# A change to a kernel

A Trainium2 kernel in raw Bass. Each change is traced through the code before it is run; then its result is given, and at the end why.

## The inputs

From the reference program:

~~~python
kernel_name = 'mk_lm_tower_d1_tok_ids512_r4_daef56'
~~~

The reference program's inputs, by name, type and shape:

~~~text
x: int32 [16, 256]
fside_BS_position: float32 [16, 256]
L0_tok_embeddings: float32 [3072, 128]
L0_tok_centers: float32 [3072]
L0_tok_log_variances: float32 [3072]
L0_attn_W_DQ: float32 [128, 64]
L0_attn_W_UQ: float32 [64, 256]
L0_attn_W_QR: float32 [64, 256]
L0_attn_W_DKV: float32 [128, 128]
L0_attn_W_UK: float32 [128, 64]
L0_attn_W_UV: float32 [128, 128]
L0_attn_W_KR: float32 [128, 64]
L0_attn_W_VR: float32 [128, 512]
L0_attn_W_O: float32 [512, 128]
L0_attn_q_ln_w: float32 [64]
L0_attn_kv_ln_w: float32 [128]
L0_attn_q_head_norm_w: float32 [64]
L0_attn_k_head_norm_w: float32 [64]
L0_ffn_w1: float32 [64, 128, 256]
L0_ffn_b1: float32 [64, 256]
L0_ffn_w2: float32 [64, 256, 128]
L0_ffn_b2: float32 [64, 128]
L0_ffn_router_w: float32 [128, 64]
L0_ffn_router_b: float32 [64]
~~~

## The kernel

This version passes the check below. Parts that the changes do not touch are left out, as marked.

~~~python
from contextlib import ExitStack
from dataclasses import dataclass
import numpy as np
import concourse.bass as bass
from concourse import mybir
F32 = mybir.dt.float32
F32R = mybir.dt.float32r
I32 = mybir.dt.int32
ACT = mybir.ActivationFunctionType
ALU = mybir.AluOpType
AX = mybir.AxisListType
P = 128
BATCH, SEQ, DIM = 16, 256, 128
TOKENS = BATCH * SEQ
# ... lines 15 to 19 left out
HEADS, KV, HD, DN, DR = 8, 2, 64, 32, 32
GROUP = HEADS // KV
LQ, LKV = 64, 128
EXPERTS, HIDDEN, ACTIVE = 64, 256, 42
# ... lines 24 to 28 left out
GT = 512
GROUPS = 4
SWEEP_TOKENS = GROUPS * GT
SWEEPS = TOKENS // SWEEP_TOKENS
WRING = 4
SPLIT_EARLY = 2
PARTS = 2
BLOCKS = 24
# ... lines 37 to 47 left out
LOW_AT, MIDDLE_AT, HIGH_AT = 34816, 53760, 135680
def after(eng, sem, value):
    if not isinstance(value, int) or value > 0:
        eng.wait_ge(sem, value)
def hold(eng, sem, value):
    eng.wait_ge(sem, value)
    if not isinstance(value, int):
        eng.nop(nofuse=True)
def chain(eng, sem, done):
    count = [done]
    def mark(instruction):
        instruction.then_inc(sem, 1)
        count[0] = count[0] + 1
    def settle():
        hold(eng, sem, count[0])
# ... lines 63 to 66 left out
def chained(eng, sem, done):
    return chain(eng, sem, done)[2]
def repeat(eng, step, n, body=2):
    for t in range(body):
        step(t, t)
    with eng.Fori(1, n // body) as i:
        for b in range(body):
            step(i * body + b, b)
# ... lines 75 to 81 stand in the diff
    with ExitStack() as whole:
        scattered = whole.enter_context(nc.semaphore("scattered"))
        rows_back = [whole.enter_context(nc.semaphore(f"rows_back{q}")) for q in range(TILES // QUAD)]
        def keep(name, shape, dt=F32):
            return whole.enter_context(nc.sbuf_tensor(name, shape, dt))
        h = keep("h", [P, TILES, DIM])
        ident = keep("ident", [P, P])
        ones_row = keep("ones_row", [1, P])
        mv = keep("mv", [P, TILES, 2])
        rstd = keep("rstd", [P, TILES])
        ones = keep("ones", [P, P])
        with ExitStack() as attention:
            def part(name, shape, dt=F32):
                return attention.enter_context(nc.sbuf_tensor(name, shape, dt))
# ... lines 96 to 117 left out
            with ExitStack() as tower:
                flag = tower.enter_context(nc.sbuf_tensor("flag", [1, 1], I32))
                e = embed_buffers(nc, tower)
                npos = tower.enter_context(nc.sbuf_tensor("npos", [P, TILES], F32))
# ... lines 122 to 128 left out
            with ExitStack() as mid:
# ... lines 130 to 136 left out
                neg_max = mid.enter_context(nc.sbuf_tensor("neg_max", [P, 4, HEADS], F32))
                rowsum = mid.enter_context(nc.sbuf_tensor("rowsum", [P, 4, HEADS], F32))
                rinv = mid.enter_context(nc.sbuf_tensor("rinv", [P, 4, HEADS], F32))
                rms_ready = mid.enter_context(nc.semaphore("rms_ready"))
                res_added = mid.enter_context(nc.semaphore("res_added"))
                tile_copied = mid.enter_context(nc.semaphore("tile_copied"))
                low = Place(nc, LOW_AT)
# ... lines 144 to 159 stand in the diff
                router, qk_normed, y_ready, mv_copied = attend(
# ... lines 161 to 167 stand in the diff
    def load(to, source):
        sp.dma_start(to, source).then_inc(loaded, 16)
        issued.append(to)
    issued = []
    half = DR // 2
    load(w["latent"][:, C_Q:C_KV], w_dq)
    load(w["latent"][:, C_KV:C_KR], w_dkv)
# ... lines 175 to 180 left out
    for g in range(KV):
# ... lines 182 to 184 left out
        rows = slice(g * HD, (g + 1) * HD)
# ... lines 186 to 193 left out
        at = slice(c * half, (c + 1) * half)
# ... lines 195 to 197 left out
def embed_buffers(nc, ctx):
    def sb(name, shape):
        return ctx.enter_context(nc.sbuf_tensor(name, shape, F32))
# ... lines 201 to 205 left out
def embed_by_block(nc, tok, pos, centers, logvar, emb, e, ident, ones, ones_row, causal, npos, wsum, rsum, source, flag,
# ... lines 207 to 210 left out
    with ExitStack() as ctx:
        def sb(name, shape, dt=F32):
            return ctx.enter_context(nc.sbuf_tensor("b_" + name, shape, dt))
        def sem(name):
            handle = ctx.enter_context(nc.semaphore("b_" + name))
            numbers.append(handle.num)
            return handle
# ... lines 218 to 241 left out
        slot = sb("slot", [P, TILES])
# ... lines 243 to 258 left out
        ps_b = ctx.enter_context(nc.psum_tensor("b_ps_b", [P, 512], F32))
# ... lines 260 to 293 left out
        def load_flag(eng, name):
            eng.wait_ge(flag_ready, 1)
            flag_of[name] = eng.value_load(flag[0:1, 0:1], min_val=0, max_val=P)
        block = ctx.enter_context(nc.Block(name="by_block"))
# ... lines 298 to 301 left out
        def _(sp):
# ... lines 303 to 309 left out
            sp.dma_start(by_slot[0:SPILL, :].rearrange("(s p) d -> p s d", p=P),
                         zeros[:].unsqueeze(1).broadcast_to([P, SLOT_TILES, P])).then_inc(cleared, 16)
# ... lines 312 to 328 left out
        def _(pool):
            pool.memset(ident[:], 0.0).then_inc(consts, 1)
# ... lines 331 to 357 left out
        def _(act):
            act.wait_ge(blocks_in, 32)
            act.activation(block_exp[:], blocks[:, 1, :], ACT.Exp, scale=-1.0).then_inc(block_expd, 1)
            def squares(q):
# ... lines 362 to 364 left out
                for k in range(QUAD):
                    t = q * QUAD + k
                    last = act.activation(square[:, q % 2, k, :], of_tile(q, k)[:, 0:P], ACT.Square,
                                          bias=npos[:, t:t + 1])
# ... lines 369 to 378 left out
            for i in range(LOADS):
# ... lines 380 to 382 left out
                act.activation(gauss_t[:, i % 2], ps_g[:, i % 2, :], ACT.Copy).then_inc(copied, 1)
            load_flag(act, "act")
        @block.vector
        def _(dve):
# ... lines 387 to 398 left out
            dve.scalar_tensor_tensor(out=abs_rows[:], in0=tok_f[:], scalar=CHR_JUMP, in1=pos_rows[:],
                                     op0=ALU.mult, op1=ALU.add).then_inc(abs_ready, 1)
# ... lines 401 to 414 left out
            dve.tensor_reduce(counts[:], own[:], AX.X, ALU.add).then_inc(counted, 1)
# ... lines 416 to 435 left out
            for q in range(QUADS):
                b, tiles = q % 2, range(QUAD)
# ... lines 438 to 469 left out
            low, high, weakest = (over_tiles(ps_b[:, edges_at][:, k * BLOCKS:(k + 1) * BLOCKS]) for k in range(3))
# ... lines 471 to 546 left out
def embed_general(nc, e, h, ident, npos, wsum_out, rsum_out, source, mixed_rows, stored, flag_of, spent):
    RING = 4
    PC = CHUNKS // PARTS
    cent, neg_prec, table = (e[k] for k in ("cent", "neg_prec", "table"))
    with ExitStack() as ctx:
        def sb(name, shape, dt=F32):
            return ctx.enter_context(nc.sbuf_tensor("g_" + name, shape, dt))
        def sem(name):
            return ctx.enter_context(nc.semaphore("g_" + name))
# ... lines 556 to 562 left out
        ps_t = [ctx.enter_context(nc.psum_tensor(f"g_ps_t{k}", [P, PC, P], F32)) for k in range(PARTS)]
        ps_h = ctx.enter_context(nc.psum_tensor("g_ps_h", [P, 2, 512], F32))
# ... lines 565 to 577 left out
        block = ctx.enter_context(nc.Block(name="g_embed"))
# ... lines 579 to 584 left out
        def _(act):
# ... lines 586 to 598 left out
            def step(t, r):
                copy_out(t - 3, 0)
                square(t, r)
                copy_out(t - 3, 1)
                exponential(t - 1, (r - 1) % RING)
# ... lines 604 to 613 left out
        def _(pool):
            def step(t, r):
                pool.wait_ge(squared, t + 1)
                pool.tensor_tensor(z[:, r, :], z[:, r, :], neg_prec[:], ALU.mult).then_inc(z_ready, 1)
# ... lines 618 to 624 left out
        def _(dve):
# ... lines 626 to 637 left out
            def step(t, r):
                if in_range(t, TILES):
                    select(t, r)
                done, ro = t - 3, (r - 3) % RING
                if in_range(done, TILES):
                    link = chained(dve, fin_step, done)
                    link(dve.reciprocal(rsum[:, ro:ro + 1], wsum[:, ro:ro + 1]))
                    dve.wait_ge(product, (done + 1) * PARTS)
                    dve.tensor_scalar(h[:, done, :], ps_h[:, ro % 2, 0:DIM], rsum[:, ro:ro + 1], None, ALU.mult
                                      ).then_inc(tile_done, 1)
                if not isinstance(t, int) or t >= 3:
                    hold(dve, tile_done, t - 2)
# ... lines 650 to 659 left out
        def _(pe):
# ... lines 661 to 677 left out
            def step(t, r):
                for k in range(PARTS):
                    turn(t, r, k)
                    multiply(t - 1, (r - 1) % 2, k)
# ... lines 682 to 685 left out
def front(nc, block, signals, h, ident, ones, w, w_loaded, wsum, rsum, source, mixed_rows, stored, rows_back, qk, v_all,
          rms, rms_ready, res_added, tile_copied):
    QUADS = TILES // QUAD
    ORDER = (0, 2, 1, 3)
    SLOTS_OF = 3
# ... lines 691 to 698 left out
    with ExitStack() as ctx:
        def sb(name, shape, dt=F32):
            return ctx.enter_context(nc.sbuf_tensor("p_" + name, shape, dt))
        def sem(name):
            return signals.enter_context(nc.semaphore("p_" + name))
# ... lines 704 to 709 left out
        rstd = sb("rstd", [P, 2, QUAD])
# ... lines 711 to 800 left out
        def _(act):
# ... lines 802 to 829 left out
            def copy_tile(n):
                if in_range(n, TILES):
# ... lines 832 to 841 left out
                    act.activation(v_all[:, t, :], ps_rkv[:, b, RES_COLS:RES_COLS + KV_COLS][:, V_AT], ACT.Copy,
                                   scale=rms_of).then_inc(tile_copied, 1)
# ... lines 844 to 958 left out
        def _(pe):
# ... lines 960 to 994 left out
            def pair(n):
                if in_range(n, TILES):
# ... lines 997 to 1001 left out
                    for m in range(2):
                        k = ORDER[(n + m) % QUAD]
                        rows = slice(m * LQ, (m + 1) * LQ)
                        pe.matmul(ps_q[:, (n + m) % SLOTS_OF, :], cq_t[rows, b, k % 2 * P:(k % 2 + 1) * P],
                                  w["q"][rows].rearrange("k j g d -> k (j g d)"), start=True, stop=True)
                    for m in range(2):
                        k, slot = ORDER[(n + m) % QUAD], (n + m) % SLOTS_OF
# ... lines 1009 to 1029 left out
def attend(nc, block, signals, h, ident, causal, w_out, k_scale, qk, v_all, rms, rms_ready, res_added, tile_copied, qkn, v_s, q_t,
# ... lines 1031 to 1033 left out
    with ExitStack() as ctx:
        def sb(name, shape, dt=F32):
            return ctx.enter_context(nc.sbuf_tensor(name, shape, dt))
        def sem(name):
            return signals.enter_context(nc.semaphore(name))
# ... lines 1039 to 1049 left out
        router = make_router(banks_s[0:2], banks_s[2:4], banks_p)
# ... lines 1051 to 1067 left out
        y_added = sem("y_added")
# ... lines 1069 to 1083 left out
        def _(act):
# ... lines 1085 to 1094 left out
            def exps(u, r, heads_of):
                if in_range(u, UNITS):
# ... lines 1097 to 1099 left out
                    for n in heads_of:
                        last = act.activation(sm[:, r, n, 0:keys], sm[:, r, n, 0:keys], ACT.Exp,
                                              bias=neg_max[:, r, n:n + 1], accum_out=rowsum[:, r, n:n + 1])
                    if HEADS - 1 in heads_of:
                        last.then_inc(exp_done, 1)
            def copy_mv(u):
                if in_range(u, UNITS):
                    act.wait_ge(mv_ready, u + 4)
                    act.activation(mv[:, bass.ds(u, 4), :], mv_ring[:], ACT.Copy).then_inc(mv_copied, 1)
            def step(u, r):
                if r == 1:
                    copy_mv(u - 9)
                if isinstance(u, int) and u == UNITS + 3:
                    router.first_exps(act, 0)
                copy_p(u - 4, r, 0)
                copy_k(u + 1, (r + 1) % 4)
                exps(u - 2, (r - 2) % 4, range(FIRST_EXPS, HEADS))
                if isinstance(u, int) and u == UNITS + 3:
                    router.copy_x(act, 1)
                if r % 2:
                    copy_p(u - 4, r, 1)
                exps(u - 1, (r - 1) % 4, range(0, FIRST_EXPS))
                if isinstance(u, int) and u == 0:
                    last_head_roots(act)
                if isinstance(u, int) and u == UNITS + 1:
                    router.root(act, 0)
                    router.norm(act, 0)
                    router.warm_exp(act)
                if isinstance(u, int) and u == UNITS + 2:
                    router.copy_x(act, 0)
                    router.norm(act, 1)
                if isinstance(u, int) and u == UNITS + 3:
                    router.second_exps(act, 0)
                    router.norm(act, 2)
# ... lines 1134 to 1143 left out
        def _(pool):
# ... lines 1145 to 1162 left out
            def step(u, r):
                norm_qk(u + 2, (r + 2) % 4)
                copy_v(u - 3, (r - 3) % 4)
                norm_p(u - 3, (r - 3) % 4)
# ... lines 1167 to 1171 left out
        def _(dve):
# ... lines 1173 to 1180 left out
            def add_y(u):
                if in_range(u, UNITS):
                    dve.wait_ge(y_ready, u + 1)
                    dve.tensor_tensor(h[:, u, :], h[:, u, :], ps_qy[:, 0, :], ALU.add).then_inc(y_added, 1)
# ... lines 1185 to 1206 left out
            def statistics(u, slot):
                if in_range(u, UNITS):
# ... lines 1209 to 1215 left out
                    dve.bn_aggr(mv_ring[:, slot, :], stats[:]).then_inc(mv_ready, 1)
            def step(u, r):
                copy_o(u - 5)
                if isinstance(u, int) and u == UNITS + 3:
                    router.maximum(dve, 0)
                    router.probabilities(dve, 0)
                    router.choose(dve, 0)
                    router.maximum(dve, 1)
                if isinstance(u, int) and u == UNITS + 4:
                    router.probabilities(dve, 1)
                    router.choose(dve, 1)
                copy_q(u, r)
                maximum(u - 1, (r - 1) % 4)
                copy_far(u, r)
                mask(u, r)
                invert(u - 2, (r - 2) % 4)
                add_y(u - 5)
                statistics(u - 5, (r - 5) % 4)
                if isinstance(u, int) and u == 0:
                    last_head_sums(dve)
                if isinstance(u, int) and u == 1:
                    last_head_rms(dve)
                if isinstance(u, int) and u == UNITS + 1:
                    dve.wait_ge(mv_copied, UNITS // 4 - 1)
                    router.shifted_of(dve, 0)
                    router.deviations(dve, 0)
            all_steps(dve, step)
        @block.tensor
        def _(pe):
# ... lines 1245 to 1301 left out
            def step(u, r):
                v = u - 4
                if isinstance(u, int) and u == UNITS + 4:
                    router.turn_x(pe, 2)
                turn_p(v, r, 0)
                if isinstance(u, int) and u == UNITS + 3:
                    router.turn_x(pe, 1)
                turn_k(u + 1, (r + 1) % 4)
                score(u, r)
                if r % 2:
                    turn_p(v, r, 1)
                project_out(u - 5)
                if isinstance(u, int) and u == UNITS + 2:
                    pe.wait_ge(masked, UNITS)
                    router.turn_x(pe, 0)
                if isinstance(u, int) and u == UNITS + 3:
                    router.logit(pe, 1)
                mix(v, r)
                if isinstance(u, int) and u == UNITS + 2:
                    router.logit(pe, 0)
                turn_q(u + 1, (r + 1) % 4)
# ... lines 1323 to 1328 left out
class Place:
    def __init__(self, nc, at):
        self.nc, self.at = nc, at
# ... lines 1332 to 1336 left out
        self.at = self.at + (size + 31) // 32 * 32
        return handle
@dataclass
class Routing:
# ... lines 1341 to 1356 left out
    turn_x: object
    logit: object
    turn_b1: object
    turn_comb: object
    hi_ready: object
    x_used: object
    exp_one: object
# ... lines 1364 to 1370 stand in the diff
    PART_TILES = (slice(0, TILES - QT), slice(TILES - QT, TILES))
    def sem(name):
        return signals.enter_context(nc.semaphore(name))
    rw = sb("rw", [P, EXPERTS])
    rb = sb("rb", [1, EXPERTS])
    shifted = sb("r_shifted", [P, TILES])
    root_of = sb("r_root", [P, TILES])
# ... lines 1378 to 1390 left out
    low = sb("low", [P, QT, 8])
# ... lines 1392 to 1402 left out
    hi_ready = sem("hi_ready")
# ... lines 1404 to 1414 left out
    comb_copied = sem("comb_copied")
    b1_turned = sem("b1_turned")
    b1_copied = sem("b1_copied")
# ... lines 1418 to 1421 left out
    def load_router(sp):
        sp.dma_start(rw[:], router_rev).then_inc(loads, 16)
        sp.dma_start(rb[:], router_b_rev.rearrange("(a n) -> a n", a=1)).then_inc(loads, 16)
# ... lines 1425 to 1427 left out
    def norm(act, q):
        if in_range(q, QUADS):
            act.wait_ge(ln_ready, 2 if q == QUADS - 1 else 1)
            after(act, turned, q - 1)
            for k in range(QT):
                t = q * QT + k
                last = act.activation(xn[:, q % 2, k, :], h[:, t, :], ACT.Identity, scale=rstd[:, t:t + 1],
                                      bias=shift[:, t:t + 1])
# ... lines 1436 to 1438 left out
    def copy_x(act, q):
        if in_range(q, QUADS):
# ... lines 1441 to 1443 left out
            act.activation(x_s[:, b], ps_x[b], ACT.Copy).then_inc(x_copied, 1)
            act.activation(x_hi[:, cols(q)], ps_x[b], ACT.Copy).then_inc(hi_ready, 1)
    def first_exps(act, q):
        if in_range(q, QUADS):
            b = q % 2
            act.wait_ge(max_ready, q + 1)
            for k in range(QT):
                last = act.activation(e1[:, b, k, :], ps_l[b][:, k * EXPERTS:(k + 1) * EXPERTS], ACT.Exp,
                                      bias=neg_max[:, b, k:k + 1], accum_out=s1[:, b, k:k + 1])
            last.then_inc(exp_one, 1)
    def second_exps(act, q):
        if in_range(q, QUADS):
            b = q % 2
            act.wait_ge(p_ready, q + 1)
            for k in range(QT):
                last = act.activation(e2[:, b, k, :], neg_p[:, b, k, :], ACT.Exp, scale=-1.0,
                                      bias=neg_r1[:, b, k:k + 1])
            last.then_inc(exp_two, 1)
    def weigh(act, q):
        if in_range(q, QUADS):
            b = q % 2
            act.wait_ge(r2_ready, q + 1)
            after(act, comb_turned, q - 1)
            for k in range(QT):
                last = act.activation(comb[:, b, k, :], top[:, b, k, :], ACT.Copy, scale=r2[:, b, k:k + 1])
            last.then_inc(comb_ready, 1)
    def copy_comb(act, q):
        if in_range(q, QUADS):
            act.wait_ge(comb_turned, q + 1)
            act.activation(comb_t[:, cols(q)], ps_c[q % 2][0:EXPERTS], ACT.Copy).then_inc(comb_copied, 1)
    def low_x(pool, q):
        pool.wait_ge(hi_ready, q + 1)
        pool.tensor_tensor(x_lo[:, cols(q)], x_s[:, q % 2], x_hi[:, cols(q)].bitcast(F32), ALU.subtract
                           ).then_inc(x_used, 1)
    def shifted_of(dve, part):
        at = PART_TILES[part]
        dve.tensor_scalar(shifted[:, at], mv[:, at, 1], LN_EPS, None, ALU.add).then_inc(var_eps, 1)
    def deviations(dve, part):
        at = PART_TILES[part]
        dve.wait_ge(rooted, part + 1)
        dve.reciprocal(rstd[:, at], root_of[:, at]).then_inc(ln_step, 1)
# ... lines 1485 to 1493 left out
    def probabilities(dve, q):
        if in_range(q, QUADS):
            b = q % 2
            dve.wait_ge(exp_one, q + 1)
            dve.scalar_tensor_tensor(out=neg_s1[:], in0=s1[:, b], scalar=-2.0, in1=s1[:, b], op0=ALU.mult,
                                     op1=ALU.add).then_inc(p_step, 1)
# ... lines 1500 to 1503 left out
    def choose(dve, q):
# ... lines 1505 to 1508 left out
        before = q * (2 * len(rounds) + 2)
# ... lines 1510 to 1525 left out
        dve.wait_ge(exp_two, q + 1)
        dve.scalar_tensor_tensor(out=top[:, b], in0=left[:], scalar=MARK, in1=e2[:, b], op0=ALU.is_gt,
                                 op1=ALU.mult).then_inc(top_step, 1)
        dve.wait_ge(top_step, before + 2 * len(rounds) + 1)
        dve.tensor_reduce(s2[:], top[:, b], AX.X, ALU.add).then_inc(top_step, 1)
        dve.wait_ge(top_step, before + 2 * len(rounds) + 2)
# ... lines 1532 to 1538 stand in the diff
            pe.wait_ge(normed, q + 1)
            after(pe, hi_ready, q - 1)
            for k in range(QT):
                last = pe.transpose(ps_x[q % 2][:, k * P:(k + 1) * P], xn[:, q % 2, k, :], ident[:])
            last.then_inc(turned, 1)
    def logit(pe, q):
        if in_range(q, QUADS):
            b = q % 2
            pe.wait_ge(loads, 32)
            after(pe, exp_one, q - 1)
            pe.matmul(ps_l[b][:, 0:QT * EXPERTS], ones_row[:],
                      rb[:].unsqueeze(1).broadcast_to([1, QT, EXPERTS]), start=True, stop=False)
            pe.wait_ge(x_copied, q + 1)
            for k in range(QT):
                last = pe.matmul(ps_l[b][:, k * EXPERTS:(k + 1) * EXPERTS], x_s[:, b, k * P:(k + 1) * P], rw[:],
                                 start=False, stop=(k == QT - 1))
# ... lines 1555 to 1563 stand in the diff
            after(pe, comb_copied, q - 1)
            pe.wait_ge(comb_ready, q + 1)
            for k in range(QT):
                last = pe.transpose(ps_c[q % 2][0:EXPERTS, k * P:(k + 1) * P], comb[:, q % 2, k, :], ident[:])
            last.then_inc(comb_turned, 1)
    return Routing(load_router, root, norm, warm_exp, copy_x, first_exps, second_exps, weigh, copy_comb, low_x,
                   shifted_of, deviations, maximum, probabilities, choose, copy_b1, turn_x, logit, turn_b1, turn_comb,
                   hi_ready, x_used, exp_one, b1_copied, comb_copied)
def route(block, router, qk_normed, y_ready, mv_copied, comb_t, comb_rows, f, loader):
    QUADS = TOKENS // GT
    @block.sync
    def _(sp):
        def write_rows(q):
            at = slice(q * GT, (q + 1) * GT)
            sp.wait_ge(router.comb_copied, q + 1)
            sp.dma_start(comb_rows[:, at], comb_t[:, at]).then_inc(f["rows_out"], 16)
# ... lines 1580 to 1587 left out
        sp.wait_ge(f["rows_out"], 16 * GROUPS)
# ... lines 1589 to 1593 left out
    def _(act):
        for s in range(1, QUADS):
# ... lines 1596 to 1600 left out
            router.copy_comb(act, s - 2)
            router.second_exps(act, s + 1)
            if s == 2:
                router.root(act, 1)
        router.copy_comb(act, QUADS - 2)
    @block.gpsimd
    def _(pool):
# ... lines 1608 to 1614 stand in the diff
        router.copy_b1(dve)
        router.probabilities(dve, 2)
        for q in range(2, QUADS):
            router.maximum(dve, q + 1)
            router.choose(dve, q)
            router.probabilities(dve, q + 1)
# ... lines 1621 to 1626 left out
    def _(pe):
        router.turn_b1(pe)
        for s in range(QUADS):
# ... lines 1630 to 1632 left out
            if s == 2:
                pe.wait_ge(router.b1_copied, 1)
            router.turn_comb(pe, s - 1)
def expert_buffers(nc, ctx, low, high):
    def sem(name):
        return ctx.enter_context(nc.semaphore(name))
    return {
        "w_raw": low("w_raw", [P, WRING, 2, HIDDEN]),
        "w_hi": low("w_hi", [P, WRING, 2, HIDDEN], F32R),
        "w_lo": high("w_lo", [P, WRING, 2, HIDDEN], F32R),
        "c_row": high("c_row", [P, WRING, SWEEP_TOKENS]),
        "b1_rows": low("b1_rows", [EXPERTS, HIDDEN]),
        "b2_rows": low("b2_rows", [EXPERTS, DIM]),
        "b1_in": sem("b1_in"),
        "b2_in": sem("b2_in"),
        "w_in": [sem(f"w_in{k}") for k in range(WRING)],
# ... lines 1649 to 1662 stand in the diff
        sp.dma_start(w_raw[:, r, 1, :].rearrange("p (c n) -> p c n", n=DIM),
                     self.w2[e].rearrange("(c p) n -> p c n", p=P)).then_inc(w_in, 16)
# ... lines 1665 to 1718 stand in the diff
                    sp.wait_ge(y_added, w * GROUPS + g + 1)
                    tiles = slice(g * GTILES, (g + 1) * GTILES)
                    sp.dma_start(y_tokens[w, :, tiles, :], h[:, w * GROUPS * GTILES:(w + 1) * GROUPS * GTILES, :]
                                 [:, tiles, :]).then_inc(stored, 16)
            with sp.Fori(1, ROUNDS) as i:
                for r in range(WRING):
                    load(0, i * WRING + r, r)
            sp.wait_ge(f["rows_out"], 16 * (TOKENS // GT))
            for w in range(1, SWEEPS):
                with sp.Fori(0, ROUNDS) as i:
                    for r in range(WRING):
                        load(w, i * WRING + r, r)
                store(w - 1)
            store(SWEEPS - 1)
# ... lines 1733 to 1819 stand in the diff
        def _(pe):
            def tokens(w, g):
                return slice(w * SWEEP_TOKENS + g * GT, w * SWEEP_TOKENS + (g + 1) * GT)
            def first(S, e, w, r, reuse):
                g, k = r % GROUPS, r // GROUPS
                if g == 0:
                    pe.wait_ge(w_split, e + 1)
                if reuse:
                    pe.wait_ge(gelu_done, S - 1)
                for c in range(HC):
                    at = slice(c * P, (c + 1) * P)
                    to = ps_h[:, r % 2, c, :]
                    pe.matmul(to, w_hi[:, k, 0, at], x_hi[:, tokens(w, g)], start=True, stop=False)
# ... lines 1833 to 1888 stand in the diff
    from concourse.bass_utils import run_bass_kernel_spmd as _run
    half = DR // 2
    inv_freq = 1.0 / 500000.0 ** (np.arange(0, DR, 2, dtype=np.float32) / DR)
    freqs = np.outer(np.arange(SEQ, dtype=np.float32), inv_freq)
    cos, sin = np.cos(freqs).astype(np.float32), np.sin(freqs).astype(np.float32)
    laid = {
# ... lines 1895 to 1897 left out
        "centers": inputs["L0_tok_centers"],
        "logvar": inputs["L0_tok_log_variances"],
    }
    for name in ("W_DQ", "W_UQ", "W_QR", "W_DKV", "W_UK", "W_UV", "W_KR", "W_VR", "W_O", "q_ln_w", "kv_ln_w",
                 "q_head_norm_w", "k_head_norm_w"):
        laid[name.lower()] = inputs["L0_attn_" + name]
# ... lines 1904 to 1910 stand in the diff
    laid["rope_sin"] = np.stack([-sin, sin])
    nc = _bacc.Bacc("TRN2", target_bir_lowering=False, num_devices=1)
    arrays, args = {}, []
    for name, value in laid.items():
        a = np.ascontiguousarray(value)
        arrays[f"in_{name}"] = a
# ... lines 1917 to 1921 left out
~~~

## The check

Each version is built for the chip and then run in the instruction-level simulator with its race detector on. The run must end, and the outputs must be finite and agree with the reference within bounds. A version can fail by a data race, a semaphore race, a deadlock, NaN or inf, wrong values, a read of memory that it has not written, or a refusal by the build. The simulator fills memory that was never written with NaN and refuses most reads of bytes that still belong to an earlier tile. The race detector takes semaphore waits and drains, with what follows from them, as order. Queue order serves between TensorE's matmuls and transposes, except in the row-tile case below; on another engine it does not order a compute instruction's write after an earlier compute instruction's read, whatever the distance. It also counts as data races, when nothing orders them, two engines on one PSUM bank and 32-partition quadrant, reads included; two matmuls from different row tiles of one tiling mode into one bank and quadrant; and two Pool instructions in which different Q7 cores both read or both write the same 16 partitions, the cores being counted from each operand's start partition. A wait on an engine's compute instruction covers its earlier compute instructions. Most reads of SBUF or PSUM bytes last written under another tensor's name are refused, padding included.

## Change 1, to the kernel above

~~~diff
--- before.py
+++ after.py
@@ -75,7 +75,7 @@
 def in_range(t, n):
     return not isinstance(t, int) or 0 <= t < n
 def lm_tower(nc, tok, pos, emb, centers, logvar, w_dq, w_uq, w_qr, w_dkv, w_uk, w_uv, w_kr, w_vr, w_o,
-             q_ln, kv_ln, q_hn, k_hn, w1, b1, w2, b2_rev, router_rev, router_b_rev, rope_cos, rope_sin, out):
+             q_ln, kv_ln, q_hn, k_hn, w1, b1, w2, b2, router_rev, router_b_rev, rope_cos, rope_sin, out):
     comb_rows = nc.dram_tensor("comb_rows", [EXPERTS, TOKENS], F32, kind="Internal").ap()
     by_slot = nc.dram_tensor("by_slot", [ROWS, P], F32, kind="Internal").ap()
     mixed_rows = nc.dram_tensor("mixed_rows", [SPILL, DIM], F32, kind="Internal").ap()
@@ -144,16 +144,17 @@
                 middle = Place(nc, MIDDLE_AT)
                 high = Place(nc, HIGH_AT)
                 f = expert_buffers(nc, mid, low, high)
-                b1_t = low("b1_t", [P, HIDDEN // P, EXPERTS])
+                b_t = low("b_t", [P, HIDDEN // P + 1, EXPERTS])
                 x_hi = middle("x_hi", [P, TOKENS], F32R)
                 x_lo = middle("x_lo", [P, TOKENS], F32R)
                 comb_t = middle("comb_t", [EXPERTS, TOKENS])
-                act_out = high("act_out", [P, 2, HIDDEN // P, GT])
-                scaled = high("scaled", [P, 4, HIDDEN // P, GT])
-                loader = ExpertLoads(f, comb_rows, w1, b1, w2, b2_rev)
+                gelu_out = high("gelu_out", [P, 4, HIDDEN // P, GT])
+                weighed = high("weighed", [P, 2, GT])
+                y_sum = high("y_sum", [P, SWEEPS, GROUPS, GT])
+                loader = ExpertLoads(f, comb_rows, w1, b1, w2, b2)
                 def make_router(ps_x, ps_l, ps_c):
                     return routing(nc, mid, Place(nc, middle.at), ps_x, ps_l, ps_c, h, ident, ones_row, router_rev,
-                                   router_b_rev, mv, rstd, x_hi, x_lo, comb_t, f, b1_t)
+                                   router_b_rev, mv, rstd, x_hi, x_lo, comb_t, f, b_t)
                 block = mid.enter_context(nc.Block(name="tower"))
                 last_heads = front(nc, block, mid, h, ident, ones, w, w_loaded, wsum, rsum, source, mixed_rows, stored,
                                    rows_back, qk, v_all, rms, rms_ready, res_added, tile_copied)
@@ -161,7 +162,7 @@
                     nc, block, mid, h, ident, causal, w["out"], w["k_scale"], qk, v_all, rms, rms_ready, res_added,
                     tile_copied, qkn, v_s, q_t, k_t, neg_max, rowsum, rinv, mv, make_router, *last_heads)
                 route(block, router, qk_normed, y_ready, mv_copied, comb_t, comb_rows, f, loader)
-                experts(nc, block, mid, middle, high, h, ident, x_hi, x_lo, comb_t, f, loader, b1_t, act_out, scaled,
+                experts(nc, block, mid, middle, high, h, ident, x_hi, x_lo, f, loader, b_t, gelu_out, weighed, y_sum,
                         router, out)
 def load_attention(sp, w, loaded, w_dq, w_uq, w_qr, w_dkv, w_uk, w_uv, w_kr, w_vr, w_o, q_ln, kv_ln, q_hn, k_hn,
                    rope_cos, rope_sin):
@@ -1364,7 +1365,7 @@
     b1_copied: object
     comb_copied: object
 def routing(nc, signals, sb, ps_x, ps_l, ps_c, h, ident, ones_row, router_rev, router_b_rev, mv, rstd, x_hi, x_lo,
-            comb_t, f, b1_t):
+            comb_t, f, b_t):
     QT = GT // P
     QUADS = TILES // QT
     HC = HIDDEN // P
@@ -1532,7 +1533,7 @@
         dve.reciprocal(r2[:, b], s2[:]).then_inc(r2_ready, 1)
     def copy_b1(dve):
         dve.wait_ge(b1_turned, 1)
-        dve.tensor_copy(b1_t[:], ps_c[1][:, 0:HC * EXPERTS].rearrange("p (c e) -> p c e", c=HC)
+        dve.tensor_copy(b_t[:], ps_c[1][:, 0:(HC + 1) * EXPERTS].rearrange("p (c e) -> p c e", c=HC + 1)
                         ).then_inc(b1_copied, 1)
     def turn_x(pe, q):
         if in_range(q, QUADS):
@@ -1555,9 +1556,11 @@
             last.then_inc(logits, 1)
     def turn_b1(pe):
         pe.wait_ge(f["b1_in"], 16)
+        pe.wait_ge(f["b2_in"], 16)
         for c in range(HC):
-            last = pe.transpose(ps_c[1][:, c * EXPERTS:(c + 1) * EXPERTS], f["b1_rows"][:, c * P:(c + 1) * P],
-                                ident[0:EXPERTS, 0:EXPERTS])
+            pe.transpose(ps_c[1][:, c * EXPERTS:(c + 1) * EXPERTS], f["b1_rows"][:, c * P:(c + 1) * P],
+                         ident[0:EXPERTS, 0:EXPERTS])
+        last = pe.transpose(ps_c[1][:, HC * EXPERTS:(HC + 1) * EXPERTS], f["b2_rows"][:], ident[0:EXPERTS, 0:EXPERTS])
         last.then_inc(b1_turned, 1)
     def turn_comb(pe, q):
         if in_range(q, QUADS):
@@ -1608,7 +1611,8 @@
         for q in range(QUADS):
             router.low_x(pool, q)
         for r in range(SPLIT_EARLY):
-            split_weights(pool, f, r, r, 32)
+            round_weights(pool, f, r, r, 32)
+            rest_of_weights(pool, f, r, f["hi_copied"], r + 1)
     @block.vector
     def _(dve):
         router.maximum(dve, 2)
@@ -1649,14 +1653,15 @@
         "row_in": [sem(f"row_in{k}") for k in range(WRING)],
         "rows_out": sem("rows_out"),
         "hi_copied": sem("hi_copied"),
+        "hi_rounded": sem("hi_rounded"),
         "w_split": sem("w_split"),
     }
 class ExpertLoads:
-    def __init__(self, f, comb_rows, w1, b1, w2, b2_rev):
-        self.f, self.comb_rows, self.w1, self.b1, self.w2, self.b2_rev = f, comb_rows, w1, b1, w2, b2_rev
+    def __init__(self, f, comb_rows, w1, b1, w2, b2):
+        self.f, self.comb_rows, self.w1, self.b1, self.w2, self.b2 = f, comb_rows, w1, b1, w2, b2
     def biases(self, sp):
         sp.dma_start(self.f["b1_rows"][:], self.b1).then_inc(self.f["b1_in"], 16)
-        sp.dma_start(self.f["b2_rows"][:], self.b2_rev).then_inc(self.f["b2_in"], 16)
+        sp.dma_start(self.f["b2_rows"][:], self.b2).then_inc(self.f["b2_in"], 16)
     def weights(self, sp, e, r):
         w_raw, w_in = self.f["w_raw"], self.f["w_in"][r]
         sp.dma_start(w_raw[:, r, 0, :], self.w1[e]).then_inc(w_in, 16)
@@ -1665,54 +1670,62 @@
     def row(self, sp, w, e, r):
         row = self.comb_rows[bass.ds(EXPERTS - 1 - e, 1), bass.ds(w * SWEEP_TOKENS, SWEEP_TOKENS)]
         sp.dma_start(self.f["c_row"][:, r, :], row.broadcast_to([P, SWEEP_TOKENS])).then_inc(self.f["row_in"][r], 16)
-def split_weights(pool, f, e, r, loaded, free=None):
+def round_weights(pool, f, e, r, loaded):
+    pool.wait_ge(f["w_in"][r], loaded)
+    pool.tensor_copy(f["w_hi"][:, r], f["w_raw"][:, r]).then_inc(f["hi_copied"], 1)
+def rest_of_weights(pool, f, r, rounded, count):
     w_raw, w_hi, w_lo = f["w_raw"], f["w_hi"], f["w_lo"]
-    pool.wait_ge(f["w_in"][r], loaded)
-    if free is not None:
-        free()
-    pool.tensor_copy(w_hi[:, r], w_raw[:, r]).then_inc(f["hi_copied"], 1)
-    pool.wait_ge(f["hi_copied"], e + 1)
+    pool.wait_ge(rounded, count)
     pool.tensor_tensor(w_lo[:, r], w_raw[:, r], w_hi[:, r].bitcast(F32), ALU.subtract).then_inc(f["w_split"], 1)
-def experts(nc, block, signals, middle, high, h, ident, x_hi, x_lo, comb_t, f, loader, b1_t, act_out, scaled, router,
+def experts(nc, block, signals, middle, high, h, ident, x_hi, x_lo, f, loader, b_t, gelu_out, weighed, y_sum, router,
             out):
     LAG = 4
     RING = LAG
+    GELUS = 4
+    YS = 2
     STEPS = GROUPS * EXPERTS
     BODY = GROUPS * WRING
     ROUNDS = EXPERTS // WRING
+    BODIES = STEPS // BODY
+    ADDS = STEPS - GROUPS
     HC = HIDDEN // P
     GTILES = GT // P
     with ExitStack() as ctx:
         def sem(name):
             return signals.enter_context(nc.semaphore(name))
-        w_hi, w_lo, c_row, b2_rows, b2_in, row_in, w_split = (
-            f[k] for k in ("w_hi", "w_lo", "c_row", "b2_rows", "b2_in", "row_in", "w_split"))
-        s_hi = middle("s_hi", [P, RING, HC, GT], F32R)
-        s_lo = middle("s_lo", [P, RING, HC, GT], F32R)
-        y_t = high("y_t", [P, GROUPS, GT])
+        w_hi, w_lo, c_row, row_in, w_split = (f[k] for k in ("w_hi", "w_lo", "c_row", "row_in", "w_split"))
+        g_hi = middle("g_hi", [P, RING, HC, GT], F32R)
+        g_lo = middle("g_lo", [P, RING, HC, GT], F32R)
         warm = high("f_warm", [P, 1])
         ps_h = ctx.enter_context(nc.psum_tensor("f_ps_h", [P, 2, HC, GT], F32))
-        ps_y = ctx.enter_context(nc.psum_tensor("f_ps_y", [P, GROUPS, GT], F32))
+        ps_y = ctx.enter_context(nc.psum_tensor("f_ps_y", [P, YS, GT], F32))
+        ps_t = ctx.enter_context(nc.psum_tensor("f_ps_t", [P, 2, GT], F32))
         hidden = sem("hidden")
         gelu_done = sem("gelu_done")
-        scaled_ready = sem("scaled_ready")
-        hi_ready = sem("s_hi_ready")
-        lo_ready = sem("s_lo_ready")
+        hi_ready = sem("g_hi_ready")
+        lo_ready = sem("g_lo_ready")
         summed = sem("summed")
-        y_copied = sem("y_copied")
+        weigh_done = sem("weigh_done")
+        added = sem("added")
         y_turned = sem("y_turned")
         y_added = sem("f_y_added")
         stored = sem("stored")
         QUADS_OF_ROUTE = TOKENS // GT
         LAST = QUADS_OF_ROUTE - 1
-        FIRST_OF_COMB = 2
         y_tokens = out.rearrange("b s d -> (b s) d").rearrange("(w t p) d -> w p t d", w=SWEEPS, p=P)
+        def bodies(eng, w, step):
+            with eng.Fori(1, BODIES if w < SWEEPS - 1 else BODIES - 1) as i:
+                for r in range(BODY):
+                    step(i, r)
+            if w == SWEEPS - 1:
+                for r in range(BODY):
+                    step(BODIES - 1, r)
         @block.sync
         def _(sp):
             def load(w, e, r):
                 hold(sp, w_split, w * EXPERTS + e - (WRING - 1))
                 loader.weights(sp, e, r)
-                hold(sp, scaled_ready, (w * EXPERTS + e) * GROUPS - (WRING - 1) * GROUPS)
+                hold(sp, weigh_done, (w * EXPERTS + e) * GROUPS - (WRING - 1) * GROUPS)
                 loader.row(sp, w, e, r)
             def store(w):
                 for g in range(GROUPS):
@@ -1733,87 +1746,111 @@
             sp.wait_ge(stored, 16 * SWEEPS * GROUPS)
         @block.gpsimd
         def _(pool):
-            def split(e, r, loaded):
-                def free():
-                    hold(pool, summed, e * GROUPS - (WRING - 1) * GROUPS)
-                split_weights(pool, f, e, r, loaded, free)
-            for r in range(SPLIT_EARLY, WRING):
-                split_weights(pool, f, r, r, 32)
-            with pool.Fori(1, SWEEPS * ROUNDS) as i:
-                for r in range(WRING):
-                    split(i * WRING + r, r, i * 32 + 32)
+            def add(w, s, r):
+                g = r % GROUPS
+                pool.wait_ge(weigh_done, w * STEPS + s + 1)
+                if not isinstance(s, int) or s >= 2 * GROUPS:
+                    pool.wait_ge(added, w * ADDS + s - 2 * GROUPS + 1)
+                pool.tensor_tensor(y_sum[:, w, g, :], y_sum[:, w, g, :], weighed[:, r % 2, :], ALU.add
+                                   ).then_inc(added, 1)
+            def rest(E, r):
+                if in_range(E, SWEEPS * EXPERTS):
+                    rest_of_weights(pool, f, r, f["hi_rounded"], E - (SPLIT_EARLY - 1))
+            def step(w, i, r):
+                if r % GROUPS == 2:
+                    rest(w * EXPERTS + i * WRING + r // GROUPS + 3, (r // GROUPS + 3) % WRING)
+                add(w, i * BODY + r, r)
+            rest(SPLIT_EARLY, SPLIT_EARLY)
+            for w in range(SWEEPS):
+                for r in range(BODY):
+                    if r >= GROUPS:
+                        step(w, 0, r)
+                    elif r == 2:
+                        rest(w * EXPERTS + 3, 3)
+                bodies(pool, w, lambda i, r: step(w, i, r))
         @block.scalar
         def _(act):
             def gelu(S, e, r):
+                if not isinstance(S, int) or S >= GELUS:
+                    act.wait_ge(lo_ready, S - (GELUS - 1))
                 hold(act, hidden, S + 1)
                 for c in range(HC):
-                    last = act.activation(act_out[:, r % 2, c, :], ps_h[:, r % 2, c, :], ACT.Gelu,
-                                          bias=b1_t[:, c, bass.ds(e, 1)])
+                    last = act.activation(gelu_out[:, r % GELUS, c, :], ps_h[:, r % 2, c, :], ACT.Gelu,
+                                          bias=b_t[:, c, bass.ds(e, 1)])
                 last.then_inc(gelu_done, 1)
-            def high(S, r, reuse):
-                act.wait_ge(scaled_ready, S + 1)
-                if reuse:
-                    act.wait_ge(summed, S - (LAG - 1))
-                act.activation(s_hi[:, r % RING], scaled[:, r % RING], ACT.Copy).then_inc(hi_ready, 1)
-            def copy_y(w, g):
-                act.wait_ge(summed, w * STEPS + (STEPS - GROUPS + g + 1))
-                act.activation(y_t[:, g, :], ps_y[:, g, :], ACT.Copy).then_inc(y_copied, 1)
+            def high(S, r):
+                if not isinstance(S, int) or S >= 0:
+                    act.wait_ge(gelu_done, S + 1)
+                    if not isinstance(S, int) or S >= RING:
+                        act.wait_ge(summed, S - (RING - 1))
+                    act.activation(g_hi[:, r % RING], gelu_out[:, r % GELUS], ACT.Copy).then_inc(hi_ready, 1)
+            def round_ahead(E, r, loaded):
+                if in_range(E, SWEEPS * EXPERTS):
+                    act.wait_ge(f["w_in"][r], loaded)
+                    if not isinstance(E, int) or E >= WRING:
+                        act.wait_ge(summed, (E - (WRING - 1)) * GROUPS)
+                    act.activation(f["w_hi"][:, r], f["w_raw"][:, r], ACT.Copy).then_inc(f["hi_rounded"], 1)
+            def step(w, i, r):
+                S, e = w * STEPS + i * BODY + r, i * WRING + r // GROUPS
+                gelu(S, e, r)
+                if w == 0 and isinstance(i, int) and i == 0 and r == 1:
+                    router.weigh(act, LAST)
+                if r % GROUPS == 1:
+                    ahead = r // GROUPS + SPLIT_EARLY
+                    round_ahead(w * EXPERTS + i * WRING + ahead, ahead % WRING,
+                                (w * ROUNDS + i + ahead // WRING) * 32 + 32)
+                high(S - 1, (r - 1) % BODY)
+                if w == 0 and isinstance(i, int) and i == 0 and r == 4:
+                    router.copy_comb(act, LAST)
             act.activation(warm[:], ident[:, 0:1], ACT.Gelu)
             act.wait_ge(router.b1_copied, 1)
             for w in range(SWEEPS):
-                start = w * STEPS
                 for r in range(BODY):
-                    if w and 1 <= r <= GROUPS:
-                        copy_y(w - 1, r - 1)
-                    gelu(start + r, r // GROUPS, r)
-                    if w == 0 and r == 1:
-                        router.weigh(act, LAST)
-                    if w or r:
-                        high(start + (r - 1), (r - 1) % BODY, w > 0 or r - 1 >= LAG)
-                    if w == 0 and r == 4:
-                        router.copy_comb(act, LAST)
-                with act.Fori(1, STEPS // BODY) as i:
-                    for r in range(BODY):
-                        gelu(start + i * BODY + r, i * WRING + r // GROUPS, r)
-                        high(start + i * BODY + (r - 1), (r - 1) % BODY, True)
-            high(SWEEPS * STEPS - 1, BODY - 1, True)
-            for g in range(GROUPS):
-                copy_y(SWEEPS - 1, g)
+                    step(w, 0, r)
+                bodies(act, w, lambda i, r: step(w, i, r))
+            high(SWEEPS * STEPS - 1, BODY - 1)
         @block.vector
         def _(dve):
-            def scale(S, rows_loaded, r, reuse):
-                g, k = r % GROUPS, r // GROUPS
+            def weigh(w, i, r):
+                s, g, k = i * BODY + r, r % GROUPS, r // GROUPS
+                S = w * STEPS + s
                 if g == 0:
-                    dve.wait_ge(row_in[k], rows_loaded)
-                if reuse:
-                    dve.wait_ge(lo_ready, S - (RING - 1))
-                dve.wait_ge(gelu_done, S + 1)
-                dve.tensor_tensor(scaled[:, r % RING], act_out[:, r % 2],
-                                  c_row[:, k, g * GT:(g + 1) * GT].unsqueeze(1).broadcast_to([P, HC, GT]), ALU.mult
-                                  ).then_inc(scaled_ready, 1)
+                    dve.wait_ge(row_in[k], (w * ROUNDS + i) * 16 + 16)
+                if isinstance(s, int) and s < GROUPS:
+                    to = y_sum[:, w, g, :]
+                else:
+                    to = weighed[:, r % 2, :]
+                    if not isinstance(s, int) or s >= GROUPS + 2:
+                        dve.wait_ge(added, w * ADDS + s - (GROUPS + 1))
+                    elif w:
+                        dve.wait_ge(added, w * ADDS)
+                dve.wait_ge(summed, S + 1)
+                dve.scalar_tensor_tensor(out=to, in0=ps_y[:, r % YS, :],
+                                         scalar=b_t[:, HC, bass.ds(i * WRING + k, 1)],
+                                         in1=c_row[:, k, g * GT:(g + 1) * GT], op0=ALU.add, op1=ALU.mult
+                                         ).then_inc(weigh_done, 1)
             def low(S, r):
-                dve.wait_ge(hi_ready, S + 1)
-                dve.tensor_tensor(s_lo[:, r % RING], scaled[:, r % RING], s_hi[:, r % RING].bitcast(F32), ALU.subtract
-                                  ).then_inc(lo_ready, 1)
+                if not isinstance(S, int) or 0 <= S < SWEEPS * STEPS:
+                    dve.wait_ge(hi_ready, S + 1)
+                    dve.tensor_tensor(g_lo[:, r % RING], gelu_out[:, r % GELUS], g_hi[:, r % RING].bitcast(F32),
+                                      ALU.subtract).then_inc(lo_ready, 1)
             def add_y(w, g):
                 dve.wait_ge(y_turned, w * GROUPS + (g + 1))
                 tiles = slice(w * (GROUPS * GTILES) + g * GTILES, w * (GROUPS * GTILES) + (g + 1) * GTILES)
-                dve.tensor_tensor(h[:, tiles, :], h[:, tiles, :], ps_y[:, g, :].rearrange("p (t d) -> p t d", d=DIM),
+                dve.tensor_tensor(h[:, tiles, :], h[:, tiles, :], ps_t[:, g % 2, :].rearrange("p (t d) -> p t d", d=DIM),
                                   ALU.add).then_inc(y_added, 1)
+            def step(w, i, r):
+                weigh(w, i, r)
+                low(w * STEPS + i * BODY + r + 2, (r + 2) % BODY)
+            dve.wait_ge(router.b1_copied, 1)
+            low(0, 0)
+            low(1, 1)
             for w in range(SWEEPS):
-                start = w * STEPS
-                rows = w * (16 * ROUNDS)
                 for r in range(BODY):
-                    if w and 2 <= r < 2 + GROUPS:
-                        add_y(w - 1, r - 2)
-                    scale(start + r, rows + 16, r, w > 0 or r >= RING)
-                    if w or r:
-                        low(start + (r - 1), (r - 1) % BODY)
-                with dve.Fori(1, STEPS // BODY) as i:
-                    for r in range(BODY):
-                        scale(start + i * BODY + r, rows + i * 16 + 16, r, True)
-                        low(start + i * BODY + (r - 1), (r - 1) % BODY)
-            low(SWEEPS * STEPS - 1, BODY - 1)
+                    step(w, 0, r)
+                    if w and r < GROUPS:
+                        add_y(w - 1, r)
+                bodies(dve, w, lambda i, r: step(w, i, r))
             for g in range(GROUPS):
                 add_y(SWEEPS - 1, g)
         @block.tensor
@@ -1833,56 +1870,49 @@
                     pe.matmul(to, w_hi[:, k, 0, at], x_lo[:, tokens(w, g)], start=False, stop=False)
                     last = pe.matmul(to, w_lo[:, k, 0, at], x_hi[:, tokens(w, g)], start=False, stop=True)
                 last.then_inc(hidden, 1)
-            def second(S, r, first_step, last_step):
-                g, k, slot = r % GROUPS, r // GROUPS, r % RING
+            def second(S, r, reuse):
+                k, slot, to = r // GROUPS, r % RING, ps_y[:, r % YS, :]
                 pe.wait_ge(lo_ready, S + 1)
+                if reuse:
+                    pe.wait_ge(weigh_done, S - (YS - 1))
                 for c in range(HC):
                     at = slice(c * P, (c + 1) * P)
-                    pe.matmul(ps_y[:, g, :], w_hi[:, k, 1, at], s_hi[:, slot, c, :], start=first_step and c == 0,
-                              stop=False)
-                    pe.matmul(ps_y[:, g, :], w_hi[:, k, 1, at], s_lo[:, slot, c, :], start=False, stop=False)
-                    last = pe.matmul(ps_y[:, g, :], w_lo[:, k, 1, at], s_hi[:, slot, c, :], start=False,
-                                     stop=last_step and c == HC - 1)
+                    pe.matmul(to, w_hi[:, k, 1, at], g_hi[:, slot, c, :], start=(c == 0), stop=False)
+                    pe.matmul(to, w_hi[:, k, 1, at], g_lo[:, slot, c, :], start=False, stop=False)
+                    last = pe.matmul(to, w_lo[:, k, 1, at], g_hi[:, slot, c, :], start=False, stop=(c == HC - 1))
                 last.then_inc(summed, 1)
-            def bias_y(w, g):
-                pe.matmul(ps_y[:, g, :], b2_rows[:], comb_t[:, tokens(w, g)], start=False, stop=False)
             def turn_y(w, g):
-                pe.wait_ge(y_copied, w * GROUPS + (g + 1))
+                n = w * GROUPS + g
+                if n < 2:
+                    pe.wait_ge(router.comb_copied, QUADS_OF_ROUTE)
+                else:
+                    pe.wait_ge(y_added, n - 1)
+                pe.wait_ge(added, (w + 1) * ADDS - (GROUPS - 1) + g)
                 for t in range(GTILES):
-                    last = pe.transpose(ps_y[:, g, t * P:(t + 1) * P], y_t[:, g, t * P:(t + 1) * P], ident[:])
+                    last = pe.transpose(ps_t[:, g % 2, t * P:(t + 1) * P], y_sum[:, w, g, t * P:(t + 1) * P], ident[:])
                 last.then_inc(y_turned, 1)
             pe.wait_ge(router.hi_ready, QUADS_OF_ROUTE)
             pe.wait_ge(router.x_used, QUADS_OF_ROUTE)
             pe.wait_ge(router.exp_one, QUADS_OF_ROUTE)
-            pe.wait_ge(b2_in, 16)
             for w in range(SWEEPS):
                 start = w * STEPS
                 for r in range(BODY):
-                    if LAG <= r < LAG + GROUPS:
-                        after(pe, y_added, (w - 1) * GROUPS + (r - LAG + 1))
-                    if w == 0 and r == LAG + FIRST_OF_COMB:
-                        pe.wait_ge(router.comb_copied, QUADS_OF_ROUTE)
-                    if r >= LAG:
-                        second(start + (r - LAG), r - LAG, r - LAG < GROUPS, False)
-                    elif w:
-                        second(start - LAG + r, BODY - LAG + r, False, True)
+                    if w or r >= LAG:
+                        second(start + r - LAG, (r - LAG) % BODY, w > 0 or r - LAG >= YS)
                     if w == 0 and r == LAG - 1:
                         router.turn_comb(pe, LAST)
                     first(start + r, w * EXPERTS + r // GROUPS, w, r, w > 0 or r >= 2)
-                    if w and 1 <= r <= GROUPS:
-                        turn_y(w - 1, r - 1)
-                    if r >= BODY - GROUPS:
-                        bias_y(w, r - (BODY - GROUPS))
-                with pe.Fori(1, STEPS // BODY) as i:
+                    if w and GROUPS - 1 <= r < 2 * GROUPS - 1:
+                        turn_y(w - 1, r - (GROUPS - 1))
+                with pe.Fori(1, BODIES) as i:
                     for r in range(BODY):
                         at = start + i * BODY
-                        second(at + (r - LAG), (r - LAG) % BODY, False, False)
+                        second(at + (r - LAG), (r - LAG) % BODY, True)
                         first(at + r, w * EXPERTS + i * WRING + r // GROUPS, w, r, True)
             for r in range(LAG):
-                second(SWEEPS * STEPS - LAG + r, BODY - LAG + r, False, True)
-                if r:
-                    turn_y(SWEEPS - 1, r - 1)
-            turn_y(SWEEPS - 1, GROUPS - 1)
+                second(SWEEPS * STEPS - LAG + r, BODY - LAG + r, True)
+            for g in range(GROUPS):
+                turn_y(SWEEPS - 1, g)
 _OUTS = [((BATCH, SEQ, DIM), "float32")]
 def kernel(**inputs):
     import concourse.bacc as _bacc
@@ -1904,7 +1934,7 @@
     laid["w1"] = inputs["L0_ffn_w1"]
     laid["b1"] = inputs["L0_ffn_b1"]
     laid["w2"] = inputs["L0_ffn_w2"]
-    laid["b2_rev"] = np.asarray(inputs["L0_ffn_b2"])[::-1]
+    laid["b2"] = inputs["L0_ffn_b2"]
     laid["router_rev"] = np.asarray(inputs["L0_ffn_router_w"])[:, ::-1]
     laid["router_b_rev"] = np.asarray(inputs["L0_ffn_router_b"])[::-1]
     laid["rope_cos"] = cos
~~~

### Trace

1. The hunks, in order.
- `lm_tower`: `b2_rev` becomes `b2`. `b1_t` becomes `b_t` [P,3,64]. `act_out`, `scaled` give way to `gelu_out`, `weighed`, `y_sum` in `high`.
- `routing`: `turn_b1` adds a transpose of `b2_rows` into `ps_c[1]` columns 128:192; `copy_b1` copies 192 columns.
- `route`: Pool's early split becomes `round_weights` plus `rest_of_weights`.
- `expert_buffers`, `ExpertLoads`: semaphore `hi_rounded`, unreversed b2.
- `experts`: `ps_y` becomes 2 banks and `ps_t` is 2 banks; rings `g_hi`, `g_lo`; semaphores `weigh_done`, `added`; Pool adds, ACT rounds weights, DVE weighs after the second matmul, and PE turns `y_sum`.

2. b2. `turn_b1` waits `b1_in` 16 and `b2_in` 16, and the source [64,128] gives [128,64]. `b_t[:, HC, e]` uses the natural order, and `row` reads `comb_rows[EXPERTS - 1 - e]`, so c_e meets b2_e. c·(W2ᵀg + b2) equals the old sum. `turn_comb` at s=2 still waits `b1_copied`, and both ACT and DVE wait `b1_copied`. Closed.

3. PSUM banks. `ps_h` 4 + `ps_y` 2 + `ps_t` 2 = 8. The old code waited `comb_copied` before group 2 of `ps_y`, the seventh bank; those are now `ps_t`. Its first two uses wait `pe.wait_ge(router.comb_copied, QUADS_OF_ROUTE)`. Closed.

4. Weight ring. Are the counts right for `hi_rounded`? ACT at r=1 rounds E=2 (count 1) and Pool's `rest(2,2)` waits E-1 = 1. At r=9, E=4, slot 0, `w_in` 64 and `summed` 4: expert 0's four second products are done. Middle: i=7, r=1 gives E=30, slot 2, `w_in` 8·32 = 256. Last: E=127 at i=15, r=5; r=9 gives 128 and `in_range` drops it. Pool: r=6 gives E=4, r=14 gives E=6, i=1 r=2 gives E=7; sweep 1's r==2 gives 67 after 66. `w_raw` is reloaded after `w_split`, which follows `hi_rounded`, so both readers are covered. Closed.

5. `gelu_out` and g rings. `gelu(S)` waits `lo_ready` S-3, which is low(S-4), itself after high(S-4). `high(S)` waits `gelu_done` S+1 on its own engine and `summed` S-3. `low(S)` has no `summed` wait; `hi_ready` S+1 carries ACT's. The final `high(511, 15)` and the range test in `low` close the ends.

6. `ps_y` and `weighed`. `second(S)` waits `weigh_done` S-1, i.e. weigh(S-2), for its bank. `weigh` writes `weighed[r % 2]` after `added` ≥ w·252+s-5, which counts add(s-2). For w=1, s=4 and 5 wait 252. Pool's add(8) waits `added` 1, which is add(4); add(4) relies on `weigh_done` 5, covering weigh(0). Each `y_sum` slot is first written by weigh at s<4. Closed.

7. Can the engines lock up? DVE runs low(0), low(1), weigh(0), low(2). weigh(0) needs second(0), issued before first(4), and second(0) needs lo 1, already given. low(2) needs high(2) after gelu(3), after first(3). At step S ACT asks `summed` up to S-4 in `high`, and second(S-4) precedes first(S). At the sweep boundary PE r=3 does second(255), first(259), turn_y(0,0), waiting `added` 249, add(252). At r=5, `y_added` ≥ 1 needs weigh(256), whose second was issued at r=4, and low(258) after gelu(259). At r=6, `y_added` ≥ 2 needs weigh(257), issued at r=5. The order resolves.

8. Turns. `added` ≥ (w+1)·252-3+g is add(252+g): 249+g for w=0. Transposing `y_sum` [feature, token] gives [token, feature], matching `h`. The `ps_t` slot is reused after `y_added` n-1, i.e. add_y(n-2). Closed.

9. Operands of `weigh`: in0 PSUM, in1 SBUF, scalar a [P,1] fp32 SBUF pointer; one PSUM tensor, all at partition 0. The scalar's column is register-held inside the loop. ACT's bias had a register column behind `hold`, whereas this one uses plain `wait_ge`. `add_y` in `attend` shows a plain symbolic wait before dynamic tensor operands. Whether a pointer scalar differs is not shown.

10. Space in `low`: 8192+8192+1024+512+768 = 18688; 34816+18688 = 53504, below 53760. Space in `middle`: three 16384 buffers, then `g_hi` and `g_lo`, 16384 each, end exactly at 135680, the start of `high`. Closed.

11. Space in `high`, in bytes per partition. `w_lo` 4·2·256·4 = 8192, ending at 143872. `c_row` 4·2048·4 = 32768, ending at 176640. `gelu_out` 4·2·512·4 = 16384, ending at 193024. `weighed` 2·512·4 = 4096, ending at 197120. `y_sum` 2·4·512·4 = 16384, ending at 213504. `warm`, rounded to 32, ends at 213536. The old list (`act_out` 8192, `scaled` 16384, `y_t` 8192) ended at 209440.

12. The Trainium skill (SBUF page) gives 224 KiB active and about 208 KiB usable after the 16 KiB descriptor scratch: 212992. The old end fits with 3552 to spare; the new end is 544 over. `y_sum` straddles the edge. Does the scratch sit at the top? The kept tensors total 16384+512+512+256+128+512 = 18304, so a 16384 scratch at the bottom would leave only 128 bytes below `LOW_AT` 34816 for the attention weights. A scratch at the top leaves 16512, a plausible size for them. `Place`'s body, with any bound test, is left out.

13. Forecast. Counts, rings and turns close; the riskiest of them, `weighed` reuse, is closed by `dve.wait_ge(added, w * ADDS + s - (GROUPS + 1))`. The one open fault is space: `y_sum` ends past 208 KiB, and it would be met first, at the build. The position of the scratch and the test in `Place` are unseen, so a pass stays quite possible.

Verdict before the run: the build refuses it (chance of passing: 46 in 100).

### Result

The version passed the check. It also gave the right result on a Trainium2 chip.

## Why change 1 passed

A near version failed with a semaphore race:

~~~text
SemaphoreRace: Activation (I-6431) increments semaphore 184:hi_copied from 2 to 3 and is not ordered after Pool (I-5296)'s wait for it >= 2, which can be met by Pool (I-5294) (incremented it to 2) and also by this update: on hardware the wait may pass after either.
~~~

From that version to this one:

~~~diff
--- before.py
+++ after.py
@@ -1613,5 +1613,5 @@
         for r in range(SPLIT_EARLY):
             round_weights(pool, f, r, r, 32)
-            rest_of_weights(pool, f, r, r)
+            rest_of_weights(pool, f, r, f["hi_copied"], r + 1)
     @block.vector
     def _(dve):
@@ -1654,4 +1654,5 @@
         "rows_out": sem("rows_out"),
         "hi_copied": sem("hi_copied"),
+        "hi_rounded": sem("hi_rounded"),
         "w_split": sem("w_split"),
     }
@@ -1673,7 +1674,7 @@
     pool.wait_ge(f["w_in"][r], loaded)
     pool.tensor_copy(f["w_hi"][:, r], f["w_raw"][:, r]).then_inc(f["hi_copied"], 1)
-def rest_of_weights(pool, f, e, r):
+def rest_of_weights(pool, f, r, rounded, count):
     w_raw, w_hi, w_lo = f["w_raw"], f["w_hi"], f["w_lo"]
-    pool.wait_ge(f["hi_copied"], e + 1)
+    pool.wait_ge(rounded, count)
     pool.tensor_tensor(w_lo[:, r], w_raw[:, r], w_hi[:, r].bitcast(F32), ALU.subtract).then_inc(f["w_split"], 1)
 def experts(nc, block, signals, middle, high, h, ident, x_hi, x_lo, f, loader, b_t, gelu_out, weighed, y_sum, router,
@@ -1755,5 +1756,5 @@
             def rest(E, r):
                 if in_range(E, SWEEPS * EXPERTS):
-                    rest_of_weights(pool, f, E, r)
+                    rest_of_weights(pool, f, r, f["hi_rounded"], E - (SPLIT_EARLY - 1))
             def step(w, i, r):
                 if r % GROUPS == 2:
@@ -1771,7 +1772,7 @@
         def _(act):
             def gelu(S, e, r):
-                hold(act, hidden, S + 1)
                 if not isinstance(S, int) or S >= GELUS:
                     act.wait_ge(lo_ready, S - (GELUS - 1))
+                hold(act, hidden, S + 1)
                 for c in range(HC):
                     last = act.activation(gelu_out[:, r % GELUS, c, :], ps_h[:, r % 2, c, :], ACT.Gelu,
@@ -1789,5 +1790,5 @@
                     if not isinstance(E, int) or E >= WRING:
                         act.wait_ge(summed, (E - (WRING - 1)) * GROUPS)
-                    act.activation(f["w_hi"][:, r], f["w_raw"][:, r], ACT.Copy).then_inc(f["hi_copied"], 1)
+                    act.activation(f["w_hi"][:, r], f["w_raw"][:, r], ACT.Copy).then_inc(f["hi_rounded"], 1)
             def step(w, i, r):
                 S, e = w * STEPS + i * BODY + r, i * WRING + r // GROUPS
~~~

The riskiest place is `w_hi`, which two engines now round: Pool through `round_weights` for experts 0 and 1, ACT through `round_ahead` from expert 2 on. Here each count has a single producer. In this version Pool's early wait is on `hi_copied` at `r + 1` (1, then 2), and only Pool increments it. ACT increments `hi_rounded`, and Pool waits for `E - (SPLIT_EARLY - 1)`: 1 for expert 2, 126 for expert 127.

In the near version both used `hi_copied`. The message says ACT's update from 2 to 3 is not ordered after Pool's wait for at least 2, which Pool's own second copy meets or ACT's update can meet. If ACT's rounding of expert 2 were counted first, that wait could pass with expert 1's copy unfinished, and the subtraction would read stale `w_hi`. The rule behind the message: beyond the increments that a wait counts, no other increment may be able to meet it, unless it is ordered after the wait or after the increments that the wait counted. The split semaphore and the count shift remove that. The moved `hold(act, hidden, S + 1)` is not what the message names.

Space also holds: the build accepted `high` ending at 213536 by the trace's sum, which recounts correctly. The version passed the simulator and gave the right result on the chip.

The trace in hindsight. Steps 12 and 13 went wrong. Step 12 took "about 208 KiB usable" as a hard bound of 212992, inferred that the 16 KiB scratch lies at the top, and step 13 made this the forecast: "`y_sum` ends past 208 KiB". The sum in step 11 is right; the limit was assumed. The SBUF page gives 224 KiB active, 229376 bytes, and marks the usable figure with "≈"; no printed line of the code places the scratch or bounds `Place`. By the result, the 544-byte overrun is no fault. The printed code could not settle the limit, so the step should have stayed open and not carried the verdict.

Step 4 checked the counts of `hi_rounded` but never asked who else increments `hi_copied`; `then_inc(f["hi_copied"], 1)` stands only in `round_weights`, called only for `SPLIT_EARLY` experts on Pool. Step 9 left the register-offset scalar in `weigh` open; the passing run shows it is accepted. Steps 5 to 8 reach the ring closures correctly.

To carry over. When part of a job on one counted semaphore moves to a second engine, check that every wait on that semaphore can be met only by the increments it means, and give the new producer its own semaphore if its updates are ordered neither after the earlier waits nor after the increments that those waits count.
